# A change to a kernel

A Trainium2 kernel in Tile for eight cores. Each change is traced through the code before it is run; then its result is given, and at the end why.

## The inputs

From the reference program:

~~~python
kernel_name = 'mk_adaln_d1_jaxref_r4_9f0040'
_drawn_inputs = setup_float32
def setup_float32(seed: int=0):
    np.random.seed(seed)
    _w = jnp.asarray
    def _L0_attn_setup():
        import jax, jax.numpy as jnp
        import numpy as np
        D_INNER = 256
        STATE = 16
        DT_RANK = 64
        def _combine(carry, nxt):
            a1, b1 = carry
            a2, b2 = nxt
            return (a1 * a2, a2 * b1 + b2)
        key = jax.random.key(0)
        k_u, k_x, k_dt, k_b = jax.random.split(key, 4)
        u = jax.random.normal(k_u, (2, 512, D_INNER), dtype=jnp.float32)
        A_log = jnp.broadcast_to(jnp.log(jnp.arange(1, STATE + 1, dtype=jnp.float32))[None, :], (D_INNER, STATE))
        W_x = jax.random.normal(k_x, (DT_RANK + 2 * STATE, D_INNER), dtype=jnp.float32) * 0.02
        W_dt = jax.random.normal(k_dt, (D_INNER, DT_RANK), dtype=jnp.float32) * 0.02
        dt_init = jnp.exp(jax.random.uniform(k_b, (D_INNER,), dtype=jnp.float32) * (np.log(0.1) - np.log(0.001)) + np.log(0.001))
        b_dt = dt_init + jnp.log(-jnp.expm1(-dt_init))
        D_param = jnp.ones((D_INNER,), dtype=jnp.float32)
        return {'u': u, 'A_log': A_log, 'W_x': W_x, 'W_dt': W_dt, 'b_dt': b_dt, 'D_param': D_param}
    _L0_attn_in = _L0_attn_setup()
    def _L0_ffn_setup():
        import jax, jax.numpy as jnp
        import numpy as np
        TOP_K = 2
        key = jax.random.key(0)
        k1, k2, k3 = jax.random.split(key, 3)
        B, S, H, E = (4, 512, 256, 8)
        hidden_states = jax.random.normal(k1, (B, S, H), dtype=jnp.float32)
        Wg = jax.random.normal(k2, (H, E), dtype=jnp.float32) * H ** (-0.5)
        We = jax.random.normal(k3, (E, H, H), dtype=jnp.float32) * H ** (-0.5)
        be = jnp.zeros((E, H), dtype=jnp.float32)
        return {'hidden_states': hidden_states, 'Wg': Wg, 'We': We, 'be': be}
    _L0_ffn_in = _L0_ffn_setup()
    _L0_c = _w((lambda *s: np.random.randn(*s).astype(np.float32) * 0.05)(8, 256))
    _L0_wmod = _w((lambda *s: np.random.randn(*s).astype(np.float32) * 0.05)(256, 6 * 256) * 256 ** (-0.5))
    _d = {'L0_attn_u': _L0_attn_in['u'], 'L0_attn_A_log': _L0_attn_in['A_log'], 'L0_attn_W_x': _L0_attn_in['W_x'], 'L0_attn_W_dt': _L0_attn_in['W_dt'], 'L0_attn_b_dt': _L0_attn_in['b_dt'], 'L0_attn_D_param': _L0_attn_in['D_param'], 'L0_ffn_Wg': _L0_ffn_in['Wg'], 'L0_ffn_We': _L0_ffn_in['We'], 'L0_ffn_be': _L0_ffn_in['be'], 'L0_c': _L0_c, 'L0_wmod': _L0_wmod}
    _x0 = _d['L0_attn_u']
    _d['L0_attn_u'] = jax.random.normal(jax.random.fold_in(jax.random.key(0), 1), (8, 1024, 256), dtype=_x0.dtype)
    del _x0
    return _d
def setup_float32(seed=0):
    import zlib
    import numpy as np
    out = dict(_drawn_inputs(seed))
    spreads = {'L0_attn_D_param': (1.0, 0.2), 'L0_ffn_be': (0.0, 0.448)}
    factors = {'L0_attn_A_log': 8.0, 'L0_attn_W_x': 5.976, 'L0_attn_W_dt': 8.0, 'L0_attn_b_dt': 7.774}
    for name, (base, spread) in spreads.items():
        noise = np.random.default_rng([zlib.crc32(name.encode()), seed]).standard_normal(out[name].shape)
        drawn = base * np.exp(spread * noise) if base else spread * noise
        out[name] = jnp.asarray(drawn.astype(out[name].dtype))
    for name, factor in factors.items():
        out[name] = (out[name] * factor).astype(out[name].dtype)
    return out
def setup_inputs():
    return {k: jnp.asarray(v).astype(jnp.bfloat16) for k, v in setup_float32(0).items()}
~~~

## The kernel

This version passes the check below.

~~~python
import concourse.bass as bass
import concourse.tile as tile
from concourse import mybir
F32 = mybir.dt.float32
BF = mybir.dt.bfloat16
A = mybir.ActivationFunctionType
O = mybir.AluOpType
PSUM = bass.MemoryType.PSUM
PT = mybir.EngineType
L, D, N, E = 1024, 256, 16, 8
NB = L // 128
CHUNKS = [(0, 128), (128, 256), (384, 256), (640, 256), (896, 128)]
G0 = 3
NA, NH, NCHT, NBDG, NPB, NPX = 8, 3, 5, 4, 3, 2
ZCH = (4,)
SENDS = [(0, 2), (2, 3), (3, 5)]
BOOST = 0.0
def input_shard_spec():
    return {
        "L0_attn_u": (("core_a", "core_b", "hbm"), None, None),
        "L0_c": (("core_a", "core_b", "hbm"), None),
    }
class Plan:
    def __init__(self):
        self.ops = []
        self.last_w = {}
        self.readers = {}
    def add(self, eng, dur, fn, r=(), w=(), lat=0.22, alt=None, boost=0.0):
        i = len(self.ops)
        deps = set()
        for key in r:
            if key in self.last_w:
                deps.add(self.last_w[key])
        for key in w:
            if key in self.last_w:
                deps.add(self.last_w[key])
            deps.update(self.readers.get(key, ()))
        for key in w:
            self.last_w[key] = i
            self.readers[key] = []
        for key in r:
            self.readers.setdefault(key, []).append(i)
        deps.discard(i)
        self.ops.append(dict(eng=eng, dur=dur, fn=fn, deps=deps, lat=lat, alt=alt, boost=boost))
        return i
    def schedule(self):
        ops = self.ops
        n = len(ops)
        succ = [[] for _ in range(n)]
        for i, o in enumerate(ops):
            for d in o["deps"]:
                succ[d].append(i)
        prio = [0.0] * n
        for i in range(n - 1, -1, -1):
            o = ops[i]
            prio[i] = o["dur"] + max((prio[s] + (o["lat"] if ops[s]["eng"] != o["eng"] else 0.08) for s in succ[i]),
                                     default=0.0)
        prio = [p + o["boost"] for p, o in zip(prio, ops)]
        left = [len(o["deps"]) for o in ops]
        ready = [0.0] * n
        free = {}
        avail = set(i for i in range(n) if left[i] == 0)
        order = []
        while avail:
            best = None
            first = {}
            for i in avail:
                for alt, e in ((0, ops[i]["eng"]), (1, ops[i]["alt"][0] if ops[i]["alt"] else None)):
                    if e is None:
                        continue
                    st = max(ready[i], free.get(e, 0.0))
                    if e not in first or st < first[e]:
                        first[e] = st
            e = min(first, key=lambda q: first[q])
            lim = first[e] + 0.03
            for i in avail:
                o = ops[i]
                if o["eng"] == e:
                    p, dur = prio[i], o["dur"]
                elif o["alt"] and o["alt"][0] == e:
                    p, dur = prio[i] + o["alt"][2], o["alt"][1]
                else:
                    continue
                st = max(ready[i], free.get(e, 0.0))
                if st <= lim and (best is None or p > best[0]):
                    best = (p, i, st, dur)
            _, i, st, dur = best
            avail.remove(i)
            fin = st + dur
            free[e] = fin
            order.append((st, i, e))
            for s in succ[i]:
                lat = ops[i]["lat"] if (ops[s]["eng"] != e or ops[i]["lat"] > 0.5) else 0.08
                ready[s] = max(ready[s], fin + lat)
                left[s] -= 1
                if left[s] == 0:
                    avail.add(s)
        return sorted(order)
def kernel(tc, ins, outs):
    nc = tc.nc
    out = outs[0]
    V, G, S, T = nc.vector, nc.gpsimd, nc.scalar, nc.tensor
    u_d = ins["L0_attn_u"]
    c_dram = nc.dram_tensor("c_scratch", [16, L], BF)
    SB = [(CHUNKS[a][0] // 128, (CHUNKS[b - 1][0] + CHUNKS[b - 1][1]) // 128) for a, b in SENDS]
    dst = [nc.dram_tensor(f"gdst{j}", [8 * 128, (b1 - b0) * D], BF) for j, (b0, b1) in enumerate(SB)]
    NC = len(CHUNKS)
    P = Plan()
    op = P.add
    with (
        tc.tile_pool(name="const", bufs=1) as cp,
        tc.tile_pool(name="psum", bufs=1, space=PSUM) as pp,
        tc.manual_schedule(engines={PT.PE, PT.Activation, PT.DVE, PT.Pool, PT.SP}),
    ):
        cache = {}
        def buf(name, slot, ver, shape, dt, pool=None):
            key = (name, slot, ver)
            if key not in cache:
                t_ = (pool or cp).tile(shape, dt, name=f"{name}{slot}", tag=f"{name}{slot}")
                cache[key] = t_
            return cache[key]
        def sb(shape, dt, name):
            t_ = cp.tile(shape, dt, name=name)
            return t_
        pver = {"pmm": 0}
        def psum(name, slot, ver, shape, dt):
            return buf(name, slot, ver, shape, dt, pp)
        ccol = sb([128, 2], BF, "ccol")
        x = sb([128, NB, D], BF, "x")
        wmod = sb([128, 2, 6 * D], BF, "wmod")
        wx = sb([96, D], BF, "wx")
        wdt = sb([128, 2, 64], BF, "wdt")
        bdt = sb([128, 2], BF, "bdt")
        alog = sb([128, 2, N], BF, "alog")
        dpar = sb([128, 2], BF, "dpar")
        wg = sb([128, 2, E], BF, "wg")
        we = sb([128, 2, E, D], BF, "we")
        be = sb([E, D], BF, "be")
        xv = u_d[0, :, :].rearrange("(c p) d -> p c d", p=128)
        wmv = ins["L0_wmod"][:, :].rearrange("(k p) m -> p k m", p=128)
        wev = ins["L0_ffn_We"][:, :, :].rearrange("e (k p) m -> k p e m", p=128)
        def load(eng, dst_, src, w, lat):
            q = nc.sync if eng == "SP" else S
            op(eng, 0.4 if eng == "SP" else 0.1, lambda: q.dma_start(dst_, src), w=[w], lat=lat)
        load("SP", ccol[:], ins["L0_c"][0, :].rearrange("(k p) -> p k", p=128), "ccol", 2.1)
        load("A", wmod[:, :, 0:768], wmv[:, :, 0:768], "wmodA", 4.2)
        load("SP", x[:, 0:G0], xv[:, 0:G0], "x0", 3.2)
        load("A", wdt[:], ins["L0_attn_W_dt"][:, :].rearrange("(k p) r -> p k r", p=128), "wdt", 4.5)
        load("SP", wx[:], ins["L0_attn_W_x"][:, :], "wx", 3.4)
        load("SP", bdt[:], ins["L0_attn_b_dt"][:].rearrange("(k p) -> p k", p=128), "bdt", 3.4)
        load("SP", alog[:], ins["L0_attn_A_log"][:, :].rearrange("(k p) n -> p k n", p=128), "alog", 3.4)
        load("SP", x[:, G0:NB], xv[:, G0:NB], "x1", 4.0)
        load("SP", dpar[:], ins["L0_attn_D_param"][:].rearrange("(k p) -> p k", p=128), "dpar", 4.0)
        load("SP", wmod[:, :, 768:1536], wmv[:, :, 768:1536], "wmodB", 5.0)
        load("SP", we[:, 0], wev[0], "we0", 5.5)
        load("SP", we[:, 1], wev[1], "we1", 6.5)
        load("SP", wg[:], ins["L0_ffn_Wg"][:, :].rearrange("(k p) e -> p k e", p=128), "wg", 6.5)
        load("SP", be[:], ins["L0_ffn_be"][:, :], "be", 6.5)
        ones = sb([128, 128], BF, "ones")
        ident = sb([128, 128], BF, "ident")
        mhalf = sb([128, NB], F32, "mhalf")
        euler = sb([128, 2], F32, "euler")
        warm = sb([128, 1], F32, "warm")
        asl = [sb([128, 1024], F32, f"as{i}") for i in range(NA)]
        op("V", 0.15, lambda: V.memset(ones[:], 1.0), w=["ones"])
        op("V", 0.05, lambda: V.memset(mhalf[:], -0.5), w=["mhalf"])
        op("V", 0.05, lambda: V.memset(euler[:], 2.718281828459045), w=["euler"])
        op("A", 1.5, lambda: S.activation(warm[:], mhalf[:, 0:1], A.Softplus), r=["mhalf"], w=["warm"])
        op("G", 0.3, lambda: G.affine_select(ident[:], ones[:], pattern=[[-1, 128]], compare_op=O.is_equal, fill=0.0,
                                             base=0, channel_multiplier=1), r=["ones"], w=["ident"])
        for i in range(NA):
            op("G", 0.08, lambda i=i: G.memset(asl[i][:, 0:1024:128], 0.0), w=[("a", i, 0), ("a", i, 1)])
        nct = sb([128, 2], F32, "nct")
        sig = sb([128, 2], F32, "sig")
        sil = sb([128, 2], F32, "sil")
        shl = sb([128, 2, 2], BF, "shl")
        op("V", 0.08, lambda: V.tensor_scalar(nct[:], ccol[:], -80.0, -1.0, op0=O.max, op1=O.mult), r=["ccol"], w=["nct"])
        op("G", 0.66, lambda: G.tensor_tensor(sig[:], euler[:], nct[:], op=O.pow), r=["nct", "euler"], w=["sig"])
        op("V", 0.08, lambda: V.tensor_scalar(sig[:], sig[:], 1.0, None, op0=O.add), r=["sig"], w=["sig"])
        op("V", 0.08, lambda: V.reciprocal(sig[:], sig[:]), r=["sig"], w=["sig"])
        op("V", 0.08, lambda: V.tensor_tensor(sil[:], sig[:], ccol[:], op=O.mult), r=["sig"], w=["sil"])
        op("V", 0.08, lambda: V.tensor_copy(shl[:, :, 0], sil[:]), r=["sil"], w=["shl"])
        op("V", 0.08, lambda: V.tensor_tensor(shl[:, :, 1], sil[:], shl[:, :, 0], op=O.subtract), r=["sil", "shl"], w=["shl"])
        mv = sb([128, NB, 2], F32, "mv")
        vpe = sb([128, NB], F32, "vpe")
        rs = sb([128, NB], F32, "rs")
        xh = sb([128, NB, D], BF, "xh")
        st8 = sb([128, NB, 6], F32, "st8")
        def ln(c0, c1, xk, g):
            for c in range(c0, c1):
                op("V", 0.34, lambda c=c: V.bn_stats(st8[:, c], x[:, c]), r=[xk], w=[("st", c)])
                op("V", 0.08, lambda c=c: V.bn_aggr(mv[:, c], st8[:, c]), r=[("st", c)], w=[("mv", c)])
            op("V", 0.08, lambda: V.tensor_scalar(vpe[:, c0:c1], mv[:, c0:c1, 1], 1e-5, None, op0=O.add),
               r=[("mv", c) for c in range(c0, c1)], w=[("vpe", g)])
            op("G", 0.5 + 0.1 * (c1 - c0), lambda: G.tensor_tensor(rs[:, c0:c1], vpe[:, c0:c1], mhalf[:, c0:c1], op=O.pow),
               r=[("vpe", g), "mhalf"], w=[("rs", g)])
            for c in range(c0, c1):
                op("V", 0.26, lambda c=c: V.tensor_scalar(xh[:, c], x[:, c], mv[:, c, 0:1], rs[:, c:c + 1],
                                                          op0=O.subtract, op1=O.mult),
                   r=[xk, ("mv", c), ("rs", g)], w=[("xh", c)])
        ln(0, G0, "x0", 0)
        mod = sb([128, 5, 2], F32, "mod")
        ca1 = sb([128, 2], F32, "ca1")
        cb1 = sb([128, 2], F32, "cb1")
        sa, sb_ = mod[:, 0], mod[:, 3]
        def new_pmm(shape, dt):
            pver["pmm"] += 1
            return psum("pmm", 0, pver["pmm"], shape, dt)
        R = {}
        def modpart(j0, j1, wkey, mk):
            def pe():
                pm = new_pmm([128, 10, 2], F32)
                R["pm"] = pm
                for j in range(j0, j1):
                    for k in range(2):
                        T.matmul(pm[:, j, :], lhsT=wmod[:, k, j * 128:(j + 1) * 128], rhs=shl[:, k, :],
                                 start=(k == 0), stop=(k == 1))
            op("T", 0.03 * (j1 - j0) * 2, pe, r=["shl", wkey], w=["pmm"])
            op("V", 0.1, lambda: V.tensor_reduce(mod[:].rearrange("p a b -> p (a b)")[:, j0:j1], R["pm"][:, j0:j1],
                                                 axis=mybir.AxisListType.X, op=O.add), r=["pmm"], w=[mk])
        wxT = sb([128, 2, 96], BF, "wxT")
        wdtT = sb([64, 2, 128], BF, "wdtT")
        bdtf = sb([128, 2], F32, "bdtf")
        uT = sb([128, 2, L], BF, "uT")
        dtrT = sb([96, L], BF, "dtrT")
        dt = sb([128, 2, L], F32, "dt")
        dtu = sb([128, 2, L], BF, "dtu")
        dtuT = sb([128, NB, D], BF, "dtuT")
        btok = sb([128, NB, N], BF, "btok")
        An = sb([128, 2, N], F32, "An")
        def tw1():
            pt = new_pmm([128, 2, 128], BF)
            R["tw"] = pt
            for k in range(2):
                T.transpose(pt[:, k, :96], wx[:, k * 128:(k + 1) * 128], ident[:96, :96])
        def tw2():
            pt = new_pmm([128, 2, 128], BF)
            R["tw"] = pt
            for k in range(2):
                T.transpose(pt[:64, k, :], wdt[:, k], ident[:])
        op("T", 0.2, tw1, r=["wx", "ident"], w=["pmm"])
        op("V", 0.17, lambda: V.tensor_copy(wxT[:], R["tw"][:, :, :96]), r=["pmm"], w=["wxT"])
        modpart(0, 6, "wmodA", "modA")
        op("V", 0.08, lambda: V.tensor_scalar(ca1[:], mod[:, 1], 1.0, None, op0=O.add), r=["modA"], w=["ca1"])
        op("T", 0.25, tw2, r=["wdt", "ident"], w=["pmm"])
        op("V", 0.2, lambda: V.tensor_copy(wdtT[:], R["tw"][:64]), r=["pmm"], w=["wdtT"])
        op("G", 0.13, lambda: G.tensor_copy(bdtf[:], bdt[:]), r=["bdt"], w=["bdtf"])
        pbi = [0]
        def new_pb():
            i = pbi[0]
            pbi[0] += 1
            return i % NPB, i
        def front(c0, c1, g):
            w = (c1 - c0) * 128
            sl = slice(c0 * 128, c1 * 128)
            for k in range(2):
                s, ver = new_pb()
                def tr(k=k, s=s, ver=ver):
                    pt = psum("pb", s, ver, [128, w], BF)
                    for c in range(c0, c1):
                        T.transpose(pt[:, (c - c0) * 128:(c - c0 + 1) * 128], xh[:, c, k * 128:(k + 1) * 128], ident[:])
                op("T", 0.11 * (c1 - c0), tr, r=[("xh", c) for c in range(c0, c1)] + ["ident"], w=[("pb", s)])
                op("A", 0.19 + w * 0.00083, lambda k=k, s=s, ver=ver: S.activation(
                    uT[:, k, sl], psum("pb", s, ver, None, None)[:], A.Identity, scale=ca1[:, k:k + 1],
                    bias=sa[:, k:k + 1]), r=[("pb", s), "ca1", "modA"], w=[("uT", g, k)])
            pieces = [(o, min(o + 512, c1 * 128)) for o in range(c0 * 128, c1 * 128, 512)]
            for pi, (a0, a1) in enumerate(pieces):
                s, ver = new_pb()
                def pj(s=s, ver=ver, a0=a0, a1=a1):
                    pd = psum("pb", s, ver, [96, 512], F32)
                    for k in range(2):
                        T.matmul(pd[:, :a1 - a0], lhsT=wxT[:, k], rhs=uT[:, k, a0:a1], start=(k == 0), stop=(k == 1))
                op("T", 0.0017 * (a1 - a0), pj, r=[("uT", g, 0), ("uT", g, 1), "wxT"], w=[("pb", s)])
                op("A", 0.1 + (a1 - a0) * 0.00083, lambda s=s, ver=ver, a0=a0, a1=a1: S.activation(
                    dtrT[:, a0:a1], psum("pb", s, ver, None, None)[:, :a1 - a0], A.Copy), r=[("pb", s)], w=[("dtrT", g, pi)])
                op("SP", 0.4, lambda a0=a0, a1=a1: nc.sync.dma_start(c_dram[:, a0:a1], dtrT[80:96, a0:a1]),
                   r=[("dtrT", g, pi)], w=[("cd", g, pi)], lat=2.2)
            s, ver = new_pb()
            def bt(s=s, ver=ver):
                pbt = psum("pb", s, ver, [128, 8, N], F32)
                for c in range(c0, c1):
                    for k in range(2):
                        T.matmul(pbt[:, c - c0], lhsT=uT[:, k, c * 128:(c + 1) * 128], rhs=wxT[:, k, 64:80],
                                 start=(k == 0), stop=(k == 1))
            op("T", 0.05 * (c1 - c0), bt, r=[("uT", g, 0), ("uT", g, 1), "wxT"], w=[("pb", s)])
            op("V", 0.13, lambda s=s, ver=ver: V.tensor_copy(btok[:, c0:c1], psum("pb", s, ver, None, None)[:, :c1 - c0]),
               r=[("pb", s)], w=[("btok", g)])
            sps = []
            for k in range(2):
                for pi, (a0, a1) in enumerate(pieces):
                    s, ver = new_pb()
                    def dm(s=s, ver=ver, a0=a0, a1=a1, k=k):
                        pt = psum("pb", s, ver, [128, 512], F32)
                        T.matmul(pt[:, :a1 - a0], lhsT=wdtT[:, k], rhs=dtrT[0:64, a0:a1], start=True, stop=True)
                    op("T", 0.00083 * (a1 - a0), dm, r=[("dtrT", g, pi), "wdtT"], w=[("pb", s)])
                    sps.append((s, ver, a0, a1, k))
            def sp(sel):
                for (s, ver, a0, a1, k) in sel:
                    S.activation(dt[:, k, a0:a1], psum("pb", s, ver, None, None)[:, :a1 - a0], A.Softplus,
                                 bias=bdtf[:, k:k + 1])
            if g == 0:
                for k in range(2):
                    sel = [q for q in sps if q[4] == k]
                    op("A", 0.1 + w * 0.00083, lambda sel=sel: sp(sel), r=[("pb", q[0]) for q in sel] + ["bdtf"],
                       w=[("dt", g, k)])
            else:
                op("A", 2.6 + 0.1 * len(sps) + 2 * w * 0.00083, lambda: sp(sps), r=[("pb", q[0]) for q in sps] + ["bdtf", "An"],
                   w=[("dt", g, 0), ("dt", g, 1)])
            for k in range(2):
                op("V", 0.07 + w * 0.00105, lambda k=k: V.tensor_tensor(dtu[:, k, sl], dt[:, k, sl], uT[:, k, sl], op=O.mult),
                   r=[("dt", g, k), ("uT", g, k)], w=[("dtu", g, k)])
            for (b0, b1) in [(q, min(q + 3, c1)) for q in range(c0, c1, 3)]:
                def tr2(b0=b0, b1=b1):
                    pt = new_pmm([128, b1 - b0, 2, 128], BF)
                    R["du"] = pt
                    for c in range(b0, b1):
                        for k in range(2):
                            T.transpose(pt[:, c - b0, k], dtu[:, k, c * 128:(c + 1) * 128], ident[:])
                op("T", 0.22 * (b1 - b0), tr2, r=[("dtu", g, 0), ("dtu", g, 1), "ident"], w=["pmm"])
                op("V", 0.08 + 0.14 * (b1 - b0), lambda b0=b0, b1=b1: V.tensor_copy(
                    dtuT[:, b0:b1], R["du"][:].rearrange("p c k d -> p c (k d)")),
                   r=["pmm"], w=[("dtuT", c) for c in range(b0, b1)])
        front(0, G0, 0)
        op("A", 1.4, lambda: S.activation(An[:], alog[:], A.Exp), r=["alog", ("dt", 0, 0), ("dt", 0, 1)], w=["An"])
        op("V", 0.08, lambda: V.tensor_scalar(An[:], An[:], -1.0, None, op0=O.mult), r=["An"], w=["An"])
        ga = sb([128, 2], F32, "ga")
        gq = sb([128, 2], F32, "gq")
        gd_ = sb([128, 2], F32, "gd_")
        gaD = sb([128, 2], F32, "gaD")
        dga = sb([128, 2, 128], BF, "dga")
        dgD = sb([128, 2, 128], BF, "dgD")
        def clampga():
            V.tensor_scalar(gq[:], mod[:, 2], -0.25, None, op0=O.min)
            V.scalar_tensor_tensor(gd_[:], mod[:, 2], 0.25, gq[:], op0=O.max, op1=O.subtract)
            V.scalar_tensor_tensor(gd_[:], mod[:, 2], 0.0, gd_[:], op0=O.is_ge, op1=O.mult)
            V.tensor_tensor(ga[:], gq[:], gd_[:], op=O.add)
            V.tensor_tensor(gaD[:], ga[:], dpar[:], op=O.mult)
        op("V", 0.7, clampga, r=["modA", "dpar"], w=["ga"])
        for k in range(2):
            op("G", 0.34, lambda k=k: G.tensor_scalar(dgD[:, k], ident[:], gaD[:, k:k + 1], 1.0, op0=O.mult, op1=O.mult),
               r=["ga", "ident"], w=["dgD"])
            op("G", 0.34, lambda k=k: G.tensor_scalar(dga[:, k], ident[:], ga[:, k:k + 1], 1.0, op0=O.mult, op1=O.mult),
               r=["ga", "ident"], w=["dga"])
        def grp(c):
            return 0 if c < G0 else 1
        asn, chn_, bdn, hn = [0], [0], [0], [0]
        hinfo = {}
        bslot = {}
        def mkbdg(c):
            s = bdn[0] % NBDG
            ver = bdn[0]
            bdn[0] += 1
            bslot[c] = (s, ver)
            def f():
                bdg = buf("bdg", s, ver, [128, N, 128], BF)
                G.affine_select(bdg[:], btok[:, c, :, None].to_broadcast([128, N, 128]),
                                pattern=[[0, N], [-1, 128]], compare_op=O.is_equal, fill=0.0,
                                base=0, channel_multiplier=1)
            op("G", 1.95, f, r=[("btok", grp(c))], w=[("bdg", s)])
        def ssm(j):
            t0, ch = CHUNKS[j]
            c0, nb = t0 // 128, ch // 128
            blocks = range(c0, c0 + nb)
            gs = sorted(set(grp(c) for c in blocks))
            npb = 512 // ch
            npt = 1024 // ch
            tsl = slice(t0, t0 + ch)
            for c in blocks:
                mkbdg(c)
            def crep_dma():
                crep = buf("crep", j % 2, j, [128, N * 256], BF)
                nc.sync.dma_start(crep[:, :N * ch].rearrange("p (n l) -> p n l", n=N),
                                  c_dram[:, tsl].unsqueeze(0).to_broadcast([128, N, ch]))
            op("SP", 0.4, crep_dma, r=[("cd", g, pi) for g in gs for pi in range(2)], w=[("crep", j % 2)],
               lat=2.2 + 0.0123 * ch)
            def accinit():
                acc = psum("acc", j % 2, j, [128, 2, D], F32)
                T.matmul(acc[:, :nb], lhsT=ident[:], rhs=x[:, c0:c0 + nb], start=True, stop=False, skip_group_check=True)
                for s in range(nb):
                    for k in range(2):
                        T.matmul(acc[:, s, k * 128:(k + 1) * 128], lhsT=uT[:, k, t0 + s * 128:t0 + (s + 1) * 128],
                                 rhs=dgD[:, k], start=False, stop=False, skip_group_check=True)
            op("T", 0.45 * nb, accinit, r=["x0", "x1", "dgD", "ident"] + [("uT", g, k) for g in gs for k in range(2)],
               w=[("acc", j % 2)])
            for k in range(2):
                hs = hn[0] % NH
                hver = hn[0]
                hn[0] += 1
                hinfo[(j, k)] = (hs, hver)
                nblk = N * ch // 512
                if j > 0:
                    ea = sb([128, N], F32, f"ea{j}{k}")
                    bf = sb([128, N], BF, f"bf{j}{k}")
                    ps, pver_ = hinfo[(j - 1, k)]
                    pch = CHUNKS[j - 1][1]
                    op("V", 0.07, lambda k=k, ea=ea: V.tensor_scalar(ea[:], An[:, k], dt[:, k, t0:t0 + 1], None, op0=O.mult),
                       r=["An", ("dt", grp(c0), k)], w=[("ea", j, k)])
                    op("A", 0.11, lambda ea=ea: S.activation(ea[:], ea[:], A.Exp), r=[("ea", j, k)], w=[("ea", j, k)])
                    def mkbf(ea=ea, bf=bf, ps=ps, pver_=pver_, pch=pch):
                        hp_ = buf("h", ps, pver_, None, None)[:, :N * pch].rearrange("p (n l) -> p n l", n=N)
                        V.tensor_tensor(bf[:], ea[:], hp_[:, :, pch - 1], op=O.mult)
                    op("V", 0.08, mkbf, r=[("ea", j, k)] + [("h", ps, q) for q in range(N * pch // 512)], w=[("bf", j, k)])
                for ti in range(N // npt):
                    an = asn[0] % NA
                    asn[0] += 1
                    if j == NC - 1:
                        op("G", 0.08, lambda an=an: G.memset(asl[an][:, 128:1024:256], 0.0),
                           w=[("a", an, 0), ("a", an, 1)])
                    for i in range(npt):
                        n = ti * npt + i
                        op("A", 0.187 + ch * 0.00083, lambda an=an, i=i, n=n, k=k: S.activation(
                            asl[an][:, i * ch + 1:(i + 1) * ch], dt[:, k, t0 + 1:t0 + ch], A.Exp, scale=An[:, k, n:n + 1]),
                           r=["An"] + [("dt", g, k) for g in gs], w=[("a", an, (i * ch) // 512)])
                    for b in range(2):
                        n0 = ti * npt + b * npb
                        s, ver = new_pb()
                        def mm(s=s, ver=ver, n0=n0, k=k):
                            pb = psum("pb", s, ver, [128, npb, ch], F32)
                            for q, c in enumerate(blocks):
                                bs, bver = bslot[c]
                                T.matmul(pb[:, :, q * 128:(q + 1) * 128], lhsT=dtuT[:, c, k * 128:(k + 1) * 128],
                                         rhs=buf("bdg", bs, bver, None, None)[:, n0:n0 + npb, :], start=True, stop=True,
                                         skip_group_check=True)
                                if j > 0 and q == 0:
                                    T.matmul(pb[:, :, 0], lhsT=ident[:], rhs=cache[("bf", j, k)][:, n0:n0 + npb],
                                             start=False, stop=True, skip_group_check=True)
                        if j > 0:
                            cache[("bf", j, k)] = bf
                        op("T", 0.46, mm, r=[("dtuT", c) for c in blocks] + [("bdg", bslot[c][0]) for c in blocks]
                           + ([("bf", j, k)] if j > 0 else []), w=[("pb", s)])
                        def sc(s=s, ver=ver, an=an, b=b, n0=n0, hs=hs, hver=hver):
                            h = buf("h", hs, hver, [128, N * 256], BF)
                            pb = psum("pb", s, ver, None, None)
                            V.tensor_tensor_scan(out=h[:, n0 * ch:(n0 + npb) * ch], data0=asl[an][:, b * 512:(b + 1) * 512],
                                                 data1=pb[:].rearrange("p n l -> p (n l)"), initial=0.0,
                                                 op0=O.mult, op1=O.add)
                        op("V", 1.12, sc, r=[("pb", s), ("a", an, b)], w=[("h", hs, 2 * ti + b)])
                    cs = chn_[0] % NCHT
                    cver = chn_[0]
                    chn_[0] += 1
                    def cm(eng, cs=cs, cver=cver, hs=hs, hver=hver, ti=ti):
                        cht = buf("cht", cs, cver, [128, 1024], BF)
                        h = buf("h", hs, hver, None, None)
                        crep = buf("crep", j % 2, j, None, None)
                        sl = slice(ti * 1024, (ti + 1) * 1024)
                        (V if eng == "V" else G).tensor_tensor(cht[:], h[:, sl], crep[:, sl], op=O.mult)
                    op("G", 2.07, cm, r=[("h", hs, 2 * ti), ("h", hs, 2 * ti + 1), ("crep", j % 2)], w=[("cht", cs)],
                       alt=("V", 0.62, -3.0))
                    def am(cs=cs, cver=cver, k=k, ti=ti):
                        cht = buf("cht", cs, cver, None, None)
                        acc = psum("acc", j % 2, j, None, None)
                        for i in range(npt):
                            for q in range(nb):
                                T.matmul(acc[:, q, k * 128:(k + 1) * 128],
                                         lhsT=cht[:, i * ch + q * 128:i * ch + (q + 1) * 128], rhs=dga[:, k],
                                         start=False, stop=(ti == N // npt - 1 and i == npt - 1), skip_group_check=True)
                    op("T", 0.85, am, r=[("cht", cs), "dga"], w=[("acc", j % 2)])
        srep = sb([128, 2, 2, 128], BF, "srep")
        gb = sb([128, D], BF, "gb")
        sbc = sb([128, 2, E, E], BF, "sbc")
        wes = sb([128, 2, E, D], BF, "wes")
        wgs = sb([128, 2, E], BF, "wgs")
        bes = sb([E, D], BF, "bes")
        lbrow = sb([1, E], BF, "lbrow")
        def prep():
            modpart(6, 10, "wmodB", "modB")
            op("V", 0.08, lambda: V.tensor_scalar(cb1[:], mod[:, 4], 1.0, None, op0=O.add), r=["modB"], w=["cb1"])
            for k in range(2):
                for i in range(2):
                    op("G", 0.34, lambda k=k, i=i: G.tensor_scalar(srep[:, k, i, :], ones[:], shl[:, k, i:i + 1], 1.0,
                                                                   op0=O.mult, op1=O.mult), r=["shl", "ones"], w=["srep"])
            def pgm():
                pg = new_pmm([128, D], F32)
                R["pg"] = pg
                for q in range(4):
                    T.matmul(pg[:], lhsT=srep[:, q // 2, q % 2, :], rhs=wmod[:, q // 2, 5 * D:6 * D],
                             start=(q == 0), stop=(q == 3))
            op("T", 0.85, pgm, r=["srep", "wmodB"], w=["pmm"])
            q_ = sb([128, D], F32, "q_")
            d_ = sb([128, D], F32, "d_")
            def cgb():
                V.tensor_scalar(q_[:], R["pg"][:], -0.25, None, op0=O.min)
                V.scalar_tensor_tensor(d_[:], R["pg"][:], 0.25, q_[:], op0=O.max, op1=O.subtract)
                V.scalar_tensor_tensor(d_[:], R["pg"][:], 0.0, d_[:], op0=O.is_ge, op1=O.mult)
                V.tensor_tensor(gb[:], q_[:], d_[:], op=O.add)
            op("V", 1.4, cgb, r=["pmm"], w=["gb"])
            for k in range(2):
                for i in range(2):
                    op("A", 1.04, lambda k=k, i=i: S.activation(wes[:, k, 4 * i:4 * i + 4], we[:, k, 4 * i:4 * i + 4],
                                                                A.Copy, scale=cb1[:, k:k + 1]),
                       r=["cb1", f"we{k}"], w=[("wes", k, i)])
                    op("V", 0.62, lambda k=k, i=i: V.tensor_tensor(
                        wes[:, k, 4 * i:4 * i + 4], wes[:, k, 4 * i:4 * i + 4],
                        gb[:, None, :].to_broadcast([128, 4, D]), op=O.mult), r=["gb", ("wes", k, i)], w=[("wes", k, i)])
            def mkw():
                G.memset(sbc[:], 0.0)
                for e in range(E):
                    G.tensor_copy(sbc[:, :, e, e], sb_)
                for k in range(2):
                    G.tensor_scalar(wgs[:, k], wg[:, k], cb1[:, k:k + 1], 1.0, op0=O.mult, op1=O.mult)
            op("G", 1.7, mkw, r=["modB", "cb1", "wg"], w=["sbc", "wgs"])
            def pb8m():
                pb8 = new_pmm([E, D], F32)
                R["pb8"] = pb8
                T.matmul(pb8[:], lhsT=ident[0:E, 0:E], rhs=be[:], start=True, stop=False)
                for e in range(E):
                    for k in range(2):
                        T.matmul(pb8[:], lhsT=sbc[:, k, e], rhs=we[:, k, e, :], start=False,
                                 stop=(e == E - 1 and k == 1))
            op("T", 3.5, pb8m, r=["sbc", "be", "we0", "we1", "ident"], w=["pmm"])
            op("V", 0.34, lambda: V.tensor_tensor(bes[:], R["pb8"][:], gb[0:E, :], op=O.mult), r=["pmm", "gb"], w=["bes"])
            def plbm():
                plb = new_pmm([1, E], F32)
                R["plb"] = plb
                for k in range(2):
                    T.matmul(plb[:], lhsT=sbc[:, k, 0, 0:1], rhs=wg[:, k, :], start=(k == 0), stop=(k == 1))
            op("T", 0.1, plbm, r=["sbc", "wg"], w=["pmm"])
            op("V", 0.1, lambda: V.tensor_copy(lbrow[:], R["plb"][:]), r=["pmm"], w=["lbrow"])
        osb = sb([128, NB, D], BF, "osb")
        pxi = [0]
        def new_px():
            i = pxi[0]
            pxi[0] += 1
            return i % NPX, i
        def ffn(j):
            t0, ch = CHUNKS[j]
            c0, nb = t0 // 128, ch // 128
            tail = j in ZCH
            s2 = j % 2
            AK = ("acc", s2)
            B = {}
            def tl(name, shape, dtp):
                B[name] = sb(shape, dtp, f"{name}_{j}")
                return B[name]
            def acc():
                return psum("acc", s2, j, None, None)
            st = tl("st", [128, 2, 6], F32)
            mv2 = tl("mv2", [128, 2, 2], F32)
            v2 = tl("v2", [128, 2], F32)
            r2 = tl("r2", [128, 2], F32)
            nm = tl("nm", [128, 2], F32)
            lg = tl("lg", [128, 2, 8], F32)
            top = tl("top", [128, 2, 8], F32)
            el = tl("el", [128, 2, 8], F32)
            gm = tl("gm", [128, 2, 8], F32)
            gs = tl("gs", [128, 2], F32)
            gmb = tl("gmb", [128, 2, 8], BF)
            def X(name, shape, dtp):
                return buf(name, s2, j, shape, dtp)
            def KK(name):
                return (name, j)
            def SK(name):
                return (name + "s", s2)
            def f0():
                for s in range(nb):
                    V.bn_stats(st[:, s], acc()[:, s])
                    V.bn_aggr(mv2[:, s], st[:, s])
                V.tensor_scalar(v2[:, :nb], mv2[:, :nb, 1], 1e-5, None, op0=O.add)
            op("V", 0.55 * nb + 0.1, f0, r=[AK], w=[KK("v2")])
            op("G", 0.45 + 0.1 * nb, lambda: G.tensor_tensor(r2[:, :nb], v2[:, :nb], mhalf[:, :nb], op=O.pow),
               r=[KK("v2")], w=[KK("r2")])
            if not tail:
                def fnm():
                    for s in range(nb):
                        G.tensor_scalar(nm[:, s:s + 1], mv2[:, s, 0:1], r2[:, s:s + 1], -1.0, op0=O.mult, op1=O.mult)
                op("G", 0.25 * nb, fnm, r=[KK("r2")], w=[KK("nm")])
            for s in range(nb):
                if tail:
                    op("V", 0.34, lambda s=s: V.tensor_scalar(
                        X("xh2", [128, 2, D], BF)[:, s], acc()[:, s], mv2[:, s, 0:1], r2[:, s:s + 1],
                        op0=O.subtract, op1=O.mult), r=[AK, KK("r2")], w=[SK("xh2")])
                else:
                    op("A", 0.4, lambda s=s: S.activation(
                        X("xh2", [128, 2, D], BF)[:, s], acc()[:, s], A.Identity, scale=r2[:, s:s + 1],
                        bias=nm[:, s:s + 1]), r=[AK, KK("nm")], w=[SK("xh2")])
            def ftr():
                pt = new_pmm([128, 2, 2, 128], BF)
                R["pt"] = pt
                for s in range(nb):
                    for k in range(2):
                        T.transpose(pt[:, s, k], X("xh2", None, None)[:, s, k * 128:(k + 1) * 128], ident[:])
            op("T", 0.22 * nb, ftr, r=[SK("xh2")], w=["pmm"])
            op("A", 0.09 + 0.22 * nb, lambda: S.activation(X("xT", [128, 2, 2, 128], BF)[:, :nb], R["pt"][:, :nb], A.Copy),
               r=["pmm"], w=[SK("xT")])
            def flg():
                pl = new_pmm([128, 2, E], F32)
                R["pl"] = pl
                xT = X("xT", None, None)
                for s in range(nb):
                    for k in range(2):
                        T.matmul(pl[:, s], lhsT=xT[:, s, k], rhs=wgs[:, k], start=(k == 0), stop=False)
                    T.matmul(pl[:, s], lhsT=ones[0:1, :], rhs=lbrow[:], start=False, stop=True)
            op("T", 0.15 * nb, flg, r=[SK("xT"), "wgs", "lbrow"], w=["pmm"])
            def fsm():
                V.tensor_copy(lg[:, :nb], R["pl"][:, :nb])
                for s in range(nb):
                    V.max(top[:, s], lg[:, s])
                V.tensor_tensor(el[:, :nb], lg[:, :nb], top[:, :nb, 0:1].to_broadcast([128, nb, 8]), op=O.subtract)
            op("V", 0.3 + 0.12 * nb, fsm, r=["pmm"], w=[KK("el")])
            op("A", 0.11, lambda: S.activation(el[:, :nb], el[:, :nb], A.Exp), r=[KK("el")], w=[KK("ee")])
            def fgm():
                for s in range(nb):
                    V.scalar_tensor_tensor(gm[:, s], lg[:, s], top[:, s, 1:2], el[:, s], op0=O.is_ge,
                                           op1=O.mult, accum_out=gs[:, s:s + 1])
                V.reciprocal(gs[:, :nb], gs[:, :nb])
                V.tensor_tensor(gmb[:, :nb], gm[:, :nb], gs[:, :nb, None].to_broadcast([128, nb, 8]), op=O.mult)
                if tail:
                    V.tensor_tensor(gm[:, :nb], gm[:, :nb], gs[:, :nb, None].to_broadcast([128, nb, 8]), op=O.mult)
            op("V", 0.35 + 0.15 * nb, fgm, r=[KK("ee")], w=[KK("gmb")])
            def fgt():
                pgt = new_pmm([E, 2, 128], BF)
                R["pgt"] = pgt
                for s in range(nb):
                    T.transpose(pgt[:, s], gmb[:, s], ident[:])
            op("T", 0.1 * nb, fgt, r=[KK("gmb")], w=["pmm"])
            op("A", 0.09 + 0.1 * nb, lambda: S.activation(X("gT", [E, 2, 128], BF)[:, :nb], R["pgt"][:, :nb], A.Copy),
               r=["pmm"], w=[SK("gT")])
            if tail:
                def fb():
                    for s in range(nb):
                        T.matmul(acc()[:, s], lhsT=X("gT", None, None)[:, s], rhs=bes[:], start=False, stop=True,
                                 skip_group_check=True)
                op("T", 0.22 * nb, fb, r=[SK("gT"), "bes"], w=[AK])
                ys = [sb([128, nb, D], F32, f"ysum{i}_{j}") for i in range(2)]
                op("A", 0.06 + 0.21 * nb, lambda: S.activation(ys[1][:], acc()[:, :nb], A.Copy), r=[AK],
                   w=[("ys", j, s) for s in range(nb)])
                for s in range(nb):
                    for q in range(4):
                        xs, xv_ = new_px()
                        def fz(q=q, s=s, xs=xs, xv_=xv_):
                            z = psum("px", xs, xv_, [128, 2, D], F32)
                            xT = X("xT", None, None)
                            for k in range(2):
                                T.matmul(z[:], lhsT=xT[:, s, k], rhs=wes[:, k, 2 * q:2 * q + 2], start=(k == 0),
                                         stop=(k == 1))
                        op("T", 0.86, fz, r=[SK("xT")] + [("wes", k, q // 2) for k in range(2)], w=[("px", xs)])
                        for e in (2 * q, 2 * q + 1):
                            def fst(e=e, s=s, xs=xs, xv_=xv_):
                                nxt = osb[:, c0 + s] if e == E - 1 else ys[e % 2][:, s]
                                V.scalar_tensor_tensor(nxt, psum("px", xs, xv_, None, None)[:, e % 2], gm[:, s, e:e + 1],
                                                       ys[(e + 1) % 2][:, s], op0=O.mult, op1=O.add)
                            op("V", 0.4, fst, r=[("ys", j, s), ("px", xs), KK("gmb")],
                               w=[("ys", j, s)] + ([("osb", c0 + s)] if e == E - 1 else []))
            else:
                for s in range(nb):
                    gk = ("gd", (2 * j + s) % 3)
                    gslot = (2 * j + s) % 3
                    def fgd(s=s, gslot=gslot):
                        gd = buf("gd", gslot, (j, s), [128, E, 128], BF)
                        G.affine_select(gd[:], gmb[:, s, :, None].to_broadcast([128, E, 128]),
                                        pattern=[[0, E], [-1, 128]], compare_op=O.is_equal, fill=0.0, base=0,
                                        channel_multiplier=1)
                    op("G", 1.05, fgd, r=[KK("gmb")], w=[gk])
                    def fb(s=s):
                        T.matmul(acc()[:, s], lhsT=X("gT", None, None)[:, s], rhs=bes[:], start=False, stop=False,
                                 skip_group_check=True)
                    op("T", 0.22, fb, r=[SK("gT"), "bes"], w=[AK])
                    xslot = (2 * j + s) % 2
                    for k in range(2):
                        for i in range(2):
                            xs, xv_ = new_px()
                            def fpx(s=s, k=k, i=i, gslot=gslot, xs=xs, xv_=xv_):
                                px = psum("px", xs, xv_, [128, 4, 128], F32)
                                gd = buf("gd", gslot, (j, s), None, None)
                                T.matmul(px[:], lhsT=X("xh2", None, None)[:, s, k * 128:(k + 1) * 128],
                                         rhs=gd[:, 4 * i:4 * i + 4], start=True, stop=True)
                            op("T", 0.43, fpx, r=[SK("xh2"), gk], w=[("px", xs)])
                            def fev(s=s, k=k, i=i, xslot=xslot, xs=xs, xv_=xv_):
                                xg = buf("xg", xslot, (j, s), [128, 2, E, 128], BF)
                                S.activation(xg[:, k, 4 * i:4 * i + 4], psum("px", xs, xv_, None, None)[:], A.Copy)
                            op("A", 0.48, fev, r=[("px", xs)], w=[("xg", xslot, k, i)])
                    for k in range(2):
                        for i in range(2):
                            def f6(s=s, k=k, i=i, xslot=xslot):
                                xg = buf("xg", xslot, (j, s), None, None)
                                for e in range(4 * i, 4 * i + 4):
                                    T.matmul(acc()[:, s], lhsT=xg[:, k, e, :], rhs=wes[:, k, e, :], start=False,
                                             stop=(k == 1 and e == E - 1), skip_group_check=True)
                            op("T", 0.86, f6, r=[("xg", xslot, k, i), ("wes", k, i)], w=[AK])
                op("A", 0.07 + 0.21 * nb, lambda: S.activation(osb[:, c0:c0 + nb], acc()[:, :nb], A.Copy),
                   r=[AK], w=[("osb", c0 + s) for s in range(nb)])
        def sends(si):
            b0, b1 = SB[si]
            def send():
                with tc.collective(replica_groups=[list(range(8))], shared_outs=[dst[si][:, :]], sems=1) as cc:
                    (recv,) = cc.sems
                    inc = cc.remote_dma_broadcast_einops(
                        dst[si][:, :], osb[:, b0:b1].rearrange("p c d -> p (c d)"), remote_sem=recv,
                        repeat="R p f -> S (R p) f")
                    cc.wait_inc(recv, inc, acquire=[dst[si][:, :]])
            op("G", 0.2, send, r=[("osb", c) for c in range(b0, b1)], w=[("dst", si), "coll"], lat=5.0)
            def store(c):
                nc.sync.dma_start(out[:, c * 128:(c + 1) * 128, :],
                                  dst[si][:, (c - b0) * D:(c - b0 + 1) * D].rearrange("(r p) d -> r p d", r=8))
            for c in range(b0, b1):
                op("SP", 0.4, lambda c=c: store(c), r=[("dst", si)], w=[("out", c)], lat=4.0)
        ssm(0)
        ln(G0, NB, "x1", 1)
        front(G0, NB, 1)
        prep()
        for j in range(1, NC):
            ssm(j)
            ffn(j - 1)
            for si, (a, b) in enumerate(SENDS):
                if b == j:
                    sends(si)
        ffn(NC - 1)
        sends(len(SENDS) - 1)
        for (_, i, e) in P.schedule():
            o = P.ops[i]
            if o["alt"]:
                o["fn"](e)
            else:
                o["fn"]()
~~~

## The check

Each version is built for the chip and then run in the instruction-level simulator with its race detector on. The run must end, and the outputs must be finite and agree with the reference within bounds. A version can fail by a data race, a semaphore race, a deadlock, NaN or inf, wrong values, a read of memory that it has not written, or a refusal by the build. The simulator fills memory that was never written with NaN and refuses most reads of bytes that still belong to an earlier tile. Tile gives a tile its slot at its first write; tiles of one tag take their slots in the order in which the code first writes them, while other ready work may be reordered; a deadlock over slots is found when the kernel is built. The race detector takes semaphore waits and drains, with what follows from them, as order. Queue order serves between TensorE's matmuls and transposes, except in the row-tile case below; on another engine it does not order a compute instruction's write after an earlier compute instruction's read, whatever the distance. It also counts as data races, when nothing orders them, two engines on one PSUM bank and 32-partition quadrant, reads included; two matmuls from different row tiles of one tiling mode into one bank and quadrant; and two Pool instructions in which different Q7 cores both read or both write the same 16 partitions, the cores being counted from each operand's start partition. A wait on an engine's compute instruction covers its earlier compute instructions. Most reads of SBUF or PSUM bytes last written under another tensor's name are refused, padding included.

## Change 1, to the kernel above

~~~diff
--- before.py
+++ after.py
@@ -9,12 +9,13 @@
 PT = mybir.EngineType
 L, D, N, E = 1024, 256, 16, 8
 NB = L // 128
-CHUNKS = [(0, 128), (128, 256), (384, 256), (640, 256), (896, 128)]
-G0 = 3
+CHUNKS = [(0, 256), (256, 256), (512, 256), (768, 256)]
+G0 = 4
 NA, NH, NCHT, NBDG, NPB, NPX = 8, 3, 5, 4, 3, 2
-ZCH = (4,)
-SENDS = [(0, 2), (2, 3), (3, 5)]
-BOOST = 0.0
+ZCH = (3,)
+SENDS = [(0, 2), (2, 3), (3, 4)]
+BOOST = {'f0T': -9.2, 'f2': -12.5, 'f2V': 17.6, 'g1T': -11.4, 's1G': -9.0, 'send': 24.5, 'ln1': -31.0, 'prepT': 10.0, 's3T': 24.3, 's2V': -4.1, 'f0V': -2.7, 'f0': -1.2, 's0': 11.9, 'f3G': 21.0, 'prepV': 7.4, 'f1V': 39.8, 'f0G': 8.0, 's3A': -28.8, 'f3T': -11.8, 's2A': -19.4, 'prepA': 13.9, 's2': 3.3, 'f3': -4.2, 's1A': 7.1, 's0T': 27.2, 's2G': -43.1, 's2T': 1.8, 's3': 0.5, 'f3A': -22.8, 'f1G': -2.4, 's1T': 12.6, 'f0A': 14.0, 's1V': -2.1}
+ALT = {0: 20, 3: 0, 2: -20, 1: 2}
 def input_shard_spec():
     return {
         "L0_attn_u": (("core_a", "core_b", "hbm"), None, None),
@@ -24,9 +25,11 @@
     def __init__(self):
         self.ops = []
         self.last_w = {}
+        self.cls = ""
         self.readers = {}
     def add(self, eng, dur, fn, r=(), w=(), lat=0.22, alt=None, boost=0.0):
         i = len(self.ops)
+        boost += BOOST.get(self.cls, 0.0) + BOOST.get(self.cls + eng, 0.0)
         deps = set()
         for key in r:
             if key in self.last_w:
@@ -251,6 +254,7 @@
             pbi[0] += 1
             return i % NPB, i
         def front(c0, c1, g):
+            P.cls = f"g{g}"
             w = (c1 - c0) * 128
             sl = slice(c0 * 128, c1 * 128)
             for k in range(2):
@@ -358,6 +362,7 @@
                                 base=0, channel_multiplier=1)
             op("G", 1.95, f, r=[("btok", grp(c))], w=[("bdg", s)])
         def ssm(j):
+            P.cls = f"s{j}"
             t0, ch = CHUNKS[j]
             c0, nb = t0 // 128, ch // 128
             blocks = range(c0, c0 + nb)
@@ -438,14 +443,14 @@
                     cs = chn_[0] % NCHT
                     cver = chn_[0]
                     chn_[0] += 1
-                    def cm(eng, cs=cs, cver=cver, hs=hs, hver=hver, ti=ti):
+                    def cm(eng="V", cs=cs, cver=cver, hs=hs, hver=hver, ti=ti):
                         cht = buf("cht", cs, cver, [128, 1024], BF)
                         h = buf("h", hs, hver, None, None)
                         crep = buf("crep", j % 2, j, None, None)
                         sl = slice(ti * 1024, (ti + 1) * 1024)
                         (V if eng == "V" else G).tensor_tensor(cht[:], h[:, sl], crep[:, sl], op=O.mult)
-                    op("G", 2.07, cm, r=[("h", hs, 2 * ti), ("h", hs, 2 * ti + 1), ("crep", j % 2)], w=[("cht", cs)],
-                       alt=("V", 0.62, -3.0))
+                    op(*(("V", 0.62) if (j == NC - 1 and k == 1 and ti == N // npt - 1) else ("G", 2.07)), cm, r=[("h", hs, 2 * ti), ("h", hs, 2 * ti + 1), ("crep", j % 2)], w=[("cht", cs)],
+                       alt=None if (j == NC - 1 and k == 1 and ti == N // npt - 1) else ("V", 0.62, ALT.get(j, -3.0)))
                     def am(cs=cs, cver=cver, k=k, ti=ti):
                         cht = buf("cht", cs, cver, None, None)
                         acc = psum("acc", j % 2, j, None, None)
@@ -463,6 +468,7 @@
         bes = sb([E, D], BF, "bes")
         lbrow = sb([1, E], BF, "lbrow")
         def prep():
+            P.cls = "prep"
             modpart(6, 10, "wmodB", "modB")
             op("V", 0.08, lambda: V.tensor_scalar(cb1[:], mod[:, 4], 1.0, None, op0=O.add), r=["modB"], w=["cb1"])
             for k in range(2):
@@ -523,6 +529,7 @@
             pxi[0] += 1
             return i % NPX, i
         def ffn(j):
+            P.cls = f"f{j}"
             t0, ch = CHUNKS[j]
             c0, nb = t0 // 128, ch // 128
             tail = j in ZCH
@@ -680,6 +687,7 @@
                 op("A", 0.07 + 0.21 * nb, lambda: S.activation(osb[:, c0:c0 + nb], acc()[:, :nb], A.Copy),
                    r=[AK], w=[("osb", c0 + s) for s in range(nb)])
         def sends(si):
+            P.cls = "send"
             b0, b1 = SB[si]
             def send():
                 with tc.collective(replica_groups=[list(range(8))], shared_outs=[dst[si][:, :]], sems=1) as cc:
@@ -695,6 +703,7 @@
             for c in range(b0, b1):
                 op("SP", 0.4, lambda c=c: store(c), r=[("dst", si)], w=[("out", c)], lat=4.0)
         ssm(0)
+        P.cls = "ln1"
         ln(G0, NB, "x1", 1)
         front(G0, NB, 1)
         prep()
~~~

### Trace

1. Hunks in order, no judgement.
 - Constants: four chunks of 256, `G0 = 4`, `ZCH = (3,)`, `SENDS` ending at 4; `BOOST` becomes a dict; `ALT` is new. These move LN groups, `front` widths, chunk loops, tail FFN, `dst` shapes.
 - `Plan`: a `cls` field; `add` adds two dict lookups to `boost`, so the emission order changes.
 - `front`, `ssm`, `prep`, `ffn`, `sends` and the spot before `ln(G0, NB, ...)` set `P.cls`.
 - `cm` gets `eng="V"` as default; the last `cm` of the last chunk is fixed to V with `alt=None`, the others take `ALT.get(j, -3.0)`.

2. Is `BOOST` legal in `add`? `cls` starts as `""`, so early lookups are for `""` and e.g. `"V"`, not in the dict: 0.0. No other printed line uses `BOOST` as a number. `ALT` has keys 0 to 3, matching j. For the fixed op, `*(("V", 0.62))` fills eng and dur, and `alt=None` sends emission to `o["fn"]()`; then `eng` is "V", which agrees with the planned engine. The engine choice is consistent.

3. Front. `front(0, 4, 0)`: w = 512. The transpose tile is 512 bf16, 1 KiB; pieces are one, (0, 512). `pj` writes 512 fp32, exactly one bank. `bt` writes c - c0 = 0..3 and the copy reads `[:, :4]`, so nothing unwritten is read. `dm` makes two pb tiles, k = 0 and 1, under `NPB` 3. `front(4, 8, 1)` gives piece (512, 1024) and two `sps`, again at most two live. `tr2` batches are (0,3),(3,4) and (4,7),(7,8): 3·2·128 bf16 = 1536 bytes. All fit a bank.

4. Are group keys right? `grp(c)` is 0 for blocks 0–3. Chunks 0 and 1 use g0 only, 2 and 3 g1 only. `crep_dma` reads `("cd", g, pi)` for pi 0 and 1; pi 1 is never written and `if key in self.last_w` drops it. Columns 0:256 and 256:512 lie in piece (0,512), 512:768 and 768:1024 in piece (512,1024). The C rows are written before each broadcast.

5. Scan resets. ch = 256, npb = 2, npt = 4, four `ti` per k. `asl` zeros sit at columns 0,128,...,896. The exps write i·256+1 to (i+1)·256, so 0, 256, 512, 768 stay zero and 128, 384, ... are overwritten. In j = 3 the leftover `G.memset(asl[an][:, 128:1024:256], 0.0)` zeros columns that now lie inside segments: does this cut the recurrence? It is added with `w=[("a", an, 0), ("a", an, 1)]` before the exps, which write the same keys, so each exp follows it and restores the columns. The exps of i = 0 cover 1..255, of i = 3 cover 769..1023. The zero never reaches a scan; the memset is merely useless.

6. PSUM accumulation in `mm`: `pb` is [128, 2, 256] fp32, 2 KiB. q = 0 writes columns 0..127 of each n with start; then the carry matmul adds on column 0 with `start=False` while its bits are set; q = 1 clears the bank's bits but not the data and writes 128..255. The Trainium skill (PSUM) says that `first_mm` clears bits, not data, and nothing accumulates after q = 1. Correct. `accinit` covers 512 columns in one start matmul, and later matmuls add.

7. Carry: `mkbf` reads `hp_[:, :, 255]` of h number 2(j-1)+k and all eight keys. Numbers for j = 1 are 2,3, slots 2,0; their sources are 0,1, slots 0,1. Number 3 reuses slot 0, whose carry reader `mkbf` (1,0) is added earlier and read key 0. The source is intact.

8. Tail FFN now has nb = 2, j = 3, s2 = 1. `xh2` for s = 0,1 comes from V; `nm` is unused. `fb` adds the bias for both s, then `ys[1]` ([128,2,256] fp32) copies `acc()[:, :2]`. For each s: e = 0 reads `ys[1]`, writes `ys[0]`; e = 1 reads `ys[0]`; ... e = 7 reads `ys[0]`, writes `osb[:, c0 + s]`. `z` is 2·256 fp32, one bank; `e % 2` picks its half. `gm` is normalised under `if tail` for both s. Every read has a writer. The two sums grow by 2 KiB in all while a whole FFN set of small tiles goes; growth is small.

9. Sends. `SB` is (0,4),(4,6),(6,8). `sends(0)` runs after `ffn(1)` when j = 2, `sends(1)` after `ffn(2)` when j = 3, `sends(2)` after the loop. Each reads `("osb", c)` for exactly those blocks, and `dst` has (b1-b0)·256 columns; `store` slices 0..1023 and 0..511. All eight output blocks are stored once. `"coll"` keeps the collectives in order.

10. Does the new order break slots? `bdg`, `cht`, `px`, `pb`, `acc`, `crep` use one key per slot, so a later version is emitted after all users of the earlier one. `h` has eight keys per slot: could scan (3,1) key 0 (h number 7, slot 1) be emitted before a `cm` of (2,0) (number 4), placed on V behind it? That would hang V on its own later instruction. `s2G` -43.1 and `ALT[2]` -20 do push those `cm` back on V.

11. Testing it: `cm` numbers are 8j+4k+ti, and `cht` has five slots, so `cm` 24, the first of chunk 3, needs `am` 19, hence all of `cm` 16..19. Until then Pool has no chunk 3 `cm` to prefer. Sixteen scans at 1.12, about 18, separate the end of scans (2,0) from scan (3,1), against four `cm` at 2.07 on Pool. Ordering by keys does not forbid the cycle; the durations make it unlikely. If a late `cm` is on Pool, V waits for another queue; a cycle would then need that queue to wait, directly or not, for V work behind the scan.

12. `xg` has four keys per slot: `fev` (1,0) could come before the last `f6` of (0,0), made weaker by `f0T` -9.2. But `accinit(2)` writes acc slot 0 after `ffn(0)`'s copy, giving those `f6` a long critical path of chunk 2, and a cycle would further need PE work behind that ACT write. Not shown by the printed lines; the exact schedule cannot be formed by hand.

13. Do boosts create an unordered access? They change only the choice among ready ops; every dependency still holds in `left[s]`, and accesses of tiles carry generated waits. No manual wait was removed, and no new engine or memory pairing appears: V `tensor_tensor` on `h` and `crep` reads SBUF at partition 0.

14. Weighing: the shapes, resets, carries, tail and sends all close. The riskiest new access is the reuse of an `h` slot under the boosted order; the `cht` limit (`NCHT` 5) and Pool's time close it in likelihood, not certainty. The forecast is a pass, with a slot deadlock at build as the main residual risk.

Verdict before the run: it passes the check (chance of passing: 80 in 100).

### Result

The version deadlocked.

~~~text
concourse.bass_interp.DeadlockException: Deadlock detected!
Tile px0_1278 (needed by I-1279, InstMatmult from kernel.py::672) is waiting for a slot of tag 'px0' (without tag= or offset=, a tile's tag is its name) of pool 'psum' (bufs=1); all of that tag's slots are held by px0_1251.
Tile xg1_1258 (needed by I-1259, InstActivation from kernel.py::677) is waiting for a slot of tag 'xg1' (without tag= or offset=, a tile's tag is its name) of pool 'const' (bufs=1); all of that tag's slots are held by xg1_1105.
If the tiles on a line above must be live at the same time, raise bufs= for their tag or give some of them another tag.
Core 0, ins I-1265, InstActivation from kernel.py::416 deadlocked waiting for instruction I-1259, InstActivation from kernel.py::677 to start in instruction I-1265
Core 0, ins I-1281, InstMatmult from kernel.py::684 deadlocked waiting for instruction I-1259, InstActivation from kernel.py::677 to complete in instruction I-1281
Core 0, ins I-1281, InstMatmult from kernel.py::684 deadlocked waiting for instruction I-1279, InstMatmult from kernel.py::672 to start in instruction I-1281
Core 0, ins I-1282, InstMatmult from kernel.py::684 deadlocked waiting for instruction I-1259, InstActivation from kernel.py::677 to complete in instruction I-1282
Core 0, ins I-1282, InstMatmult from kernel.py::684 deadlocked waiting for instruction I-1281, InstMatmult from kernel.py::684 to start in instruction I-1282
Core 0, ins I-1283, InstMatmult from kernel.py::684 deadlocked waiting for instruction I-1282, InstMatmult from kernel.py::684 to start in instruction I-1283
Core 0, ins I-1286, InstMatmult from kernel.py::684 deadlocked waiting for instruction I-1284, Ins
~~~

## Trying a fix

Step 12 found it: `xg1_1258` waits for `xg1_1105`, so I-1259 was emitted before that tile's last reader, likely queued behind I-1279 on TensorE. The first `fev` must claim all four keys. Step 11's `h` slots have the same slip; the first scan must claim all eight.

~~~diff
--- before.py
+++ after.py
@@ -440,5 +440,6 @@
                                                  data1=pb[:].rearrange("p n l -> p (n l)"), initial=0.0,
                                                  op0=O.mult, op1=O.add)
-                        op("V", 1.12, sc, r=[("pb", s), ("a", an, b)], w=[("h", hs, 2 * ti + b)])
+                        op("V", 1.12, sc, r=[("pb", s), ("a", an, b)],
+                           w=[("h", hs, q) for q in range(8)] if ti + b == 0 else [("h", hs, 2 * ti + b)])
                     cs = chn_[0] % NCHT
                     cver = chn_[0]
@@ -676,5 +677,7 @@
                                 xg = buf("xg", xslot, (j, s), [128, 2, E, 128], BF)
                                 S.activation(xg[:, k, 4 * i:4 * i + 4], psum("px", xs, xv_, None, None)[:], A.Copy)
-                            op("A", 0.48, fev, r=[("px", xs)], w=[("xg", xslot, k, i)])
+                            op("A", 0.48, fev, r=[("px", xs)],
+                               w=[("xg", xslot, a, b) for a in range(2) for b in range(2)] if k + i == 0
+                               else [("xg", xslot, k, i)])
                     for k in range(2):
                         for i in range(2):
~~~

The opening write of each `xg` or `h` version now follows every planned reader of the slot's previous version, and the other writes follow that opening write. Dependencies still point only to earlier ops, so the plan has no cycle. Tiles and byte totals stay the same. The emission order shifts, which could expose a fault hidden behind the deadlock, but the remaining slotted tags already use one key per slot. A pass is likely. Chance of passing: 88 in 100.

The patched version passed the check.

The run confirms that the deadlock is gone; the patched version was not run on a chip. The `xg` hunk cures the fault. It gives up little: quarter (0, 0) is now always emitted first, while the tile was already freed only as a whole. No run showed a deadlock over `h`, and its hunk was not tested alone. That the last reader stood behind I-1279 remains a guess at left-out lines.

## Why change 1 failed

A tag's slot is given at the first write of the new tile, as the check's text says, and freed only after all users of the old one, as the message shows; `Plan` tracked quarters, as the code shows. An emission order that is legal by keys can therefore be illegal by slots. The passing kernel had the same lines; only its order, with other chunks and without boosts, protected it.

On a chip. The build stops while the instructions are being ordered, so no program exists and nothing reaches a chip.

The trace in hindsight. Step 12 reached the place, then dismissed it: "But `accinit(2)` writes acc slot 0 after `ffn(0)`'s copy, giving those `f6` a long critical path". That is priority, not a dependency. It weighed `f0T` alone; `add` sums both lookups, so TensorE operations of `ffn(0)` get -1.2 - 9.2 = -10.4. `ffn(1)` uses the other `acc` slot, so no key made its `fev` of the first three quarters wait for all of `ffn(0)`'s `f6` on the same `xg` slot; only the last quarter's did, because the `f6` are chained through `AK`.

The "PE work behind that ACT write" it asked for is printed: each `fpx` needs a `px` slot that an ACT `fev` must free.

The pair is likely chunks 0 and 1 at s = 1; the message names no chunk.

Steps 10 and 11 named the same mismatch for `h`, with eight keys per slot. Durations are no proof there either, and the patched version turns that order into a dependency. Step 14 ranked `h` above `xg`, yet the run deadlocked on `xg`.

To carry over. When a change reorders emission by priorities, compare the dependency keys with the slot tags: where several keys share one tile, look for a new version's first write that can be emitted before the old version's last user, where that user stands on a queue which the write blocks, directly or through another queue.
